# A change to a kernel

A Trainium2 kernel in raw Bass. Each change is traced through the code before it is run; then its result is given, and at the end why.

## The inputs

The reference program's inputs, by name, type and shape:

~~~text
x: float32 [4, 56, 56, 128]
L0_conv_ln1_w: float32 [128]
L0_conv_ln1_b: float32 [128]
L0_conv_w_qkv: float32 [128, 384]
L0_conv_b_qkv: float32 [384]
L0_conv_rpb: float32 [4, 49]
L0_conv_w_proj: float32 [128, 128]
L0_conv_b_proj: float32 [128]
L0_conv_ln2_w: float32 [128]
L0_conv_ln2_b: float32 [128]
L0_conv_w_fc1: float32 [128, 512]
L0_conv_b_fc1: float32 [512]
L0_conv_w_fc2: float32 [512, 128]
L0_conv_b_fc2: float32 [128]
L1_attn_Wq: float32 [128, 128]
L1_attn_bq: float32 [128]
L1_attn_Wk: float32 [128, 128]
L1_attn_bk: float32 [128]
L1_attn_Wv: float32 [128, 128]
L1_attn_bv: float32 [128]
L1_ffn_sigma: float32 [16]
L1_ffn_phi: float32 [4096, 16]
L1_ffn_M_u: float32 [4, 3, 128, 128]
L1_ffn_M_phi_plus: float32 [4, 16, 128, 128]
L1_ffn_M_phi_minus: float32 [4, 16, 128, 128]
L1_ffn_log_weights: float32 [4]
L1_ffn_gumbel: float32 [4]
~~~

## The kernel

This version passes the check below. Parts that the changes do not touch are left out, as marked.

~~~python
import concourse.bass as bass
from concourse import mybir
from concourse.alu_op_type import AluOpType as ALU
from contextlib import ExitStack
import numpy as np
F32 = mybir.dt.float32
BF16 = mybir.dt.bfloat16
I32 = mybir.dt.int32
ACT = mybir.ActivationFunctionType
NB, T, C, NH, HD = 4, 3136, 128, 4, 32
G = 98
TB = 112
NJ = 7
ROWS = NB * NJ
PW = 62
EPS = 1e-5
SC = HD ** -0.5
BIG = 1.0e30
FC, NCH, SLOTS = 28, 28, 784
TERMS = [(0, 0), (0, 1), (0, 2), (1, 0), (1, 1), (1, 2), (2, 0)]
KF = 16 * len(TERMS)
# ... lines 22 to 27 stand in the diff
    def tick(self, ins):
        self.n += 1
        ins.then_inc(self.sem, 1)
class Carver:
    def __init__(self, buf):
        self.buf, self.at = buf, 0
    def part(self, dims, parts=128):
        n = int(np.prod(dims))
        v = self.buf[0:parts, self.at:self.at + n]
        self.at += n
        if len(dims) == 2:
            return v.rearrange("p (a b) -> p a b", a=dims[0])
        if len(dims) == 3:
            return v.rearrange("p (a b c) -> p a b c", a=dims[0], b=dims[1])
        return v
def col_of(a):
    return a.rearrange("(p o) -> p o", o=1)
def row_of(a):
    return a.rearrange("(o p) -> o p", o=1).broadcast_to([128, a.shape[0]])
def spread_steps(plan, at, *events):
    plan.setdefault(at, []).extend(events)
MIDDLE = "q_mom m_mom c_mom u_mom m_norm c_norm u_norm p_mix".split()
def order_ab():
    first, rest, fill = {}, {}, {}
    def put(at, firsts="", rests="", fills="", n=0, half=0):
        for plan, kinds in ((first, firsts), (rest, rests), (fill, fills)):
            for k in kinds.split():
                spread_steps(plan, at, (k, 2 * n + half if k[2:] in ("mom", "norm") else n))
    for g in range(ROWS):
        b, i = g // NJ, g % NJ
        q0 = LEAD + NJ * (g - 2) - 2 if g > 1 else 3 * g
        put(q0, rests="q_mom", n=g)
        put(q0 + 1, rests="q_mom q_root", n=g, half=1)
        put(q0 + 2, rests="q_norm", n=g)
        put(q0 + 3, rests="q_norm", n=g, half=1)
        put(max(q0 + 4, LEAD + 3 + g if g < 3 else 0), rests="q_pre", n=g)
        put(q0 + 4, fills="q_turn", n=g)
        put(q0 + 5, firsts="q_xt", fills="q_qk", n=g)
        put(q0 + 6, firsts="q_keep", fills="q_value", n=g)
        put(q0 + 7, firsts="q_vadd", n=g)
        m0 = LEAD + NJ * g + 13
        put(m0, fills="m_proj", n=g)
# ... lines 70 to 84 left out
        a0 = LEAD + NT * b + 13 + 6 * NJ + 15
# ... lines 86 to 90 left out
        a1 = a0 + 3 + wait + (NJ, NJ, 4, 1)[b] * i
        put(a1 - (b == 3 and i > 0), rests="a_pre", n=g)
        put(a1, fills="a_apply", n=g)
        put(a1 + 1, firsts="a_add", rests="u_mom", n=g)
        put(a1 + 2, rests="u_mom u_root", n=g, half=1)
        put(a1 + 3 + wait, rests="u_norm", n=g)
        put(a1 + 4 + wait, rests="u_norm", n=g, half=1)
        if b == 0 and i in (3, 6):
            put(a1 + 5 + wait, rests="x_again", n=i // 4)
    put(LEAD + 10, rests="p_load")
    for i, at in enumerate((7, 8, 10, 11, 12, 14)):
        put(LEAD + at, rests="z_clear", n=i)
    put(LEAD + 16, rests="p_pick")
    put(LEAD + 17, rests="p_root")
    for i in range(4):
        put(LEAD + 14 + 4 * i, rests="x_load", n=i)
        put(LEAD + 56 + 4 * i, rests="x_load", n=4 + i)
    for c in range(9):
        u = LEAD + 16 + 14 * c
        for half in range(2):
            put(u + 4 * half, rests="p_fetch", n=2 * c + half)
            for i in range(2):
                put(u + 4 * half + i + 2, rests="p_mix", n=4 * c + 2 * half + i)
        put(u + 8, rests="p_sum", n=c)
        put(u + 9, fills="p_turn", n=c)
        for i in range(3):
            put(u + 10 + 2 * i, firsts="p_cast", n=3 * c + i)
        for i in range(2):
            put(u + 11 + 2 * i, firsts="p_rest", n=2 * c + i)
    p = LEAD + NT * 3 + 1
    put(p, rests="p_phi p_vload")
    for c in range(7):
        if c < 6:
            put(p + 3 + 6 * c, rests="p_vload", n=c + 1)
        for half in range(2):
            put(p + 4 + 6 * c + half, fills="p_vdft", n=2 * c + half)
        put(p + 6 + 6 * c, firsts="p_vf", n=c)
        for i in range(3):
            put(p + 7 + 6 * c + i, rests="p_cut", n=3 * c + i)
    f = LEAD + NT * 4 + 7
    put(f - 1, rests="f_rev")
    put(f - 1, rests="f_load", n=0)
    put(f - 1, rests="f_tables")
    put(f - 1, rests="f_load", n=1)
    for at, (w, i) in enumerate(SPECTRUM_ORDER):
        u = f + 1 if at < 2 else f + 3 + at // 2 if at < 60 else f + 33 + (at - 60) // 4
        if i < 2:
# ... lines 138 to 151 stand in the diff
            put(u, rests="w_load", n=x)
        if (w, i) in ((6, 5), (7, 5)):
            put(u, rests="t_load", n=w - 6)
        if w == 7 and i == 5:
            put(u, rests="u_load")
# ... lines 157 to 162 stand in the diff
    put(f + 29, rests="f_load", n=7)
    order = [("setup", 0)]
    tiles, done = NB * NT, []
    for u in range(max(max(first), max(rest), max(fill)) + 1):
        n = u - LEAD
        order += [("setup", i) for i, at in ((1, 2), (2, 6), (3, 11)) if u == at]
        tile = lambda *stages: [(k, n - lag) for lag, k in stages
                                if 0 <= n - lag < tiles and (k != "row" or (n - lag) % NJ == NJ - 1)]
        kept = tile((5, "keep"))
        order += tile((3, "inv")) + [x for x in kept if x not in done] + tile((7, "row")) + first.get(u, [])
        order += tile((4, "turn"), (3, "snorm"), (2, "prob"), (6, "out"), (3, "v_load"), (0, "scores"))
        parts = rest.get(u, [])
        gelu = [i + 1 for i, (k, _) in enumerate(parts) if k == "m_gelu"]
        if gelu and any(k == "q_norm" for k, _ in parts):
            done = tile((4, "keep"))
            parts = parts[:gelu[0]] + done + parts[gelu[0]:]
        cut = next((i + 1 for i, (k, _) in enumerate(parts) if k in MIDDLE), 0)
        order += parts[:cut] + tile((0, "smax")) + parts[cut:] + fill.get(u, [])
    return order
EMPTIED = {"q_turn": ("xtq q_xt",), "q_qk": ("q q_keep", "k q_keep"), "q_value": ("v q_vadd",), "m_proj": ("x1 m_add",),
           "m_turn": ("xtm m_xt",), "m_fc1": ("hid m_gelu", "hid m_gelu"), "m_fc1b": ("hid m_gelub", "hid m_gelub"),
           "m_fc2": ("x2 m_add2",), "m_cov": ("csum c_sum", "xta c_xt"), "a_kv": ("kvb a_kv",), "a_sum": ("kvs a_sum",),
           "a_apply": ("t2 a_add",), "p_turn": ("rest p_rest",), "p_vdft": ("vf p_vf",)}
def bank_table(order):
    at = {event: i for i, event in enumerate(order)}
    table, banks = {}, [(-1, None)] * 4
    for k, n in order:
        for f, by in enumerate(EMPTIED.get(k, ())):
            signal, event = by.split()
            if k == "p_vdft" and n % 2:
                table[k, n, f] = (table[k, n - 1, f][0], None)
                continue
            i = min(range(4), key=lambda i: banks[i][0])
            table[k, n, f] = (i, banks[i][1])
            by, done = {"m_fc1": (n, 4 * n + f + 1), "m_fc1b": (n, 4 * n + f + 3), "p_turn": (2 * n, 2 * n + 1),
                        "p_vdft": (n // 2, n // 2 + 1)}.get(k, (n, n + 1))
            banks[i] = (at[event, by], (signal, done))
    return table
class Front:
    def __init__(self, nc, ctx, D, S, chains):
        self.D, self.S = D, S
# ... lines 204 to 208 left out
        self.XR = sb("XR", [TB, 3 * NJ, 512])
# ... lines 210 to 217 left out
        self.XNu = [z.part([4, 128], TB) for _ in range(2)]
# ... lines 219 to 221 left out
        self.rs = [[z.part([4], TB) for _ in range(2)] for _ in range(4)]
        self.nb = [z.part([4], TB) for _ in range(2)]
# ... lines 224 to 256 left out
    def row(self, g):
        return self.XR[:, g % (3 * NJ), :]
    def rows(self, g):
        return self.row(g).rearrange("j (m c) -> j m c", m=4)
# ... lines 261 to 274 left out
    def tensor(self, e):
        S = self.S
        po = self.psum[6]
        for k, n in self.order:
            if k == "setup" and n == 0:
                e.wait_ge(S["d_first"], 16 * 5)
            elif k == "q_turn":
                e.wait_ge(S["xnq"], 2 * n + 2)
# ... lines 283 to 295 left out
            elif k == "scores":
                b, i, x = n // NT, n // 7 % 7, n % 7
                if x == 0:
                    e.wait_ge(S["q"], n // 7 + 1)
                    e.wait_ge(S["k"], NJ * b + min(i + 1, NJ - 1) + 1)
# ... lines 301 to 368 left out
            elif k == "a_kv":
                p = self.bank(e, k, n)
                e.wait_ge(S["csum"], NJ * n + NJ)
# ... lines 372 to 378 left out
            elif k == "a_apply":
                p = self.bank(e, k, n)
                e.wait_ge(S["xta"], n + 1)
                e.wait_ge(S["kvw"], 2 * (n // NJ) + 2)
# ... lines 383 to 408 left out
        S, D, col = self.S, self.D, self.col
# ... lines 410 to 418 left out
    def scalar(self, e):
        S, col = self.S, self.col
        for k, n in self.order:
            if k == "setup" and n == 0:
                self.load_columns(e)
                e.wait_ge(S["cleared"], 3)
                e.activation(col[0:TB, 15:16], self.XNc[0][:, 0, 128:129], ACT.Identity)
                e.wait_ge(S["d_first"], 16 * 5)
            elif k == "q_norm":
# ... lines 428 to 432 left out
                for m in (2 * h, 2 * h + 1):
                    ins = e.activation(self.XNq[g % 2][:, m, :], self.row(g)[:, 128 * m:128 * m + 128], ACT.Identity,
                                       bias=self.nb[g % 2][:, m:m + 1], scale=self.rs[0][g % 2][:, m:m + 1])
                ins.then_inc(S["xnq"], 1)
            elif k == "q_xt":
# ... lines 438 to 440 left out
                e.activation(self.XTq[n % 2], self.filled("q_turn", n)[:, 0:448], ACT.Identity, bias=col[:, 1:2],
                             scale=col[:, 0:1]).then_inc(S["xtq"], 1)
            elif k == "q_keep":
                b, i = n // NJ, n % NJ
# ... lines 445 to 450 left out
                e.activation(self.qT[b % 2][:, 448 * i:448 * i + 448].rearrange("c (x r w) -> c r x w", x=7, r=8),
                             p.rearrange("c (r x w) -> c r x w", r=8, x=7), ACT.Identity,
                             bias=col[:, 10:11], scale=-SC).then_inc(S["q"], 1)
# ... lines 454 to 459 left out
                e.activation(self.kP[b % 2][:, 3 + 8 * i:11 + 8 * i, 3:59], p.rearrange("c (r w) -> c r w", w=56),
                             ACT.Identity, bias=col[:, 3:4]).then_inc(S["k"], 1)
            elif k == "prob":
# ... lines 463 to 465 left out
                for j in range(2):
                    ins = e.activation(self.PB[n % 3][:, j, :], self.SB[n % 3][:, j, :], ACT.Exp,
                                       bias=self.mx[n % 4][:, j:j + 1], scale=-1.0,
# ... lines 469 to 477 left out
            elif k == "row":
# ... lines 479 to 484 left out
            elif k == "m_xt":
                if n == 0:
                    e.wait_ge(S["d_rest"], self.n_rest)
                e.wait_ge(S["tm"], n + 1)
                if n:
                    e.wait_ge(S["fc1"], 4 * n)
                e.activation(self.XTm, self.filled("m_turn", n)[:, 0:448], ACT.Identity, bias=col[:, 5:6],
                             scale=col[:, 4:5]).then_inc(S["xtm"], 1)
            elif k in ("m_gelu", "m_gelub"):
                if k == "m_gelu" and n >= 1:
                    e.wait_ge(S["fc2"], n)
                for f in (0, 1) if k == "m_gelu" else (2, 3):
                    e.wait_ge(S["fc1"], 4 * n + f + 1)
                    p = self.filled("m_fc1" if f < 2 else "m_fc1b", n, f % 2)
                    e.activation(self.HT[:, f, :], p[:, 0:448], ACT.Gelu, bias=col[:, 6 + f:7 + f]).then_inc(S["hid"], 1)
            elif k == "c_xt":
                e.wait_ge(S["tc"], n + 1)
                if n >= 8:
                    e.wait_ge(S["app"], n - 7)
                e.activation(self.XTa[n % 8], self.filled("m_cov", n, 1)[:, 0:448], ACT.Copy).then_inc(S["xta"], 1)
            elif k == "p_pick":
                e.wait_ge(S["pz"], 1)
                e.activation(self.tm[:, 4:8], self.tm[:, 0:4], ACT.Exp, accum_out=self.tm[:, 17:18]).then_inc(S["pexp"], 1)
            elif k == "p_cast":
                c, i = n // 3, n % 3
                wide = 512 if c < 8 else 384
                if i == 0:
                    e.wait_ge(S["mturn"], c + 1)
                else:
                    e.wait_ge(S["rest"], 2 * c + i)
                if c:
                    e.wait_ge(S[f"d_mo{i}"], 32 * c)
                src = self.filled("p_turn", c) if i == 0 else self.mr
                e.activation(self.mo[i][:, 0:wide], src[:, 0:wide], ACT.Copy).then_inc(S["cast"], 1)
            elif k == "p_root":
                for i in range(2):
                    if i == 0:
                        e.wait_ge(S["d_sg"], 16 * 4)
                    else:
                        e.wait_ge(S["root"], 1)
# ... lines 525 to 530 stand in the diff
                    e.wait_ge(S["root"], 2)
                else:
                    e.wait_ge(S["vcut"], n)
# ... lines 534 to 539 stand in the diff
        v.wait_ge(ch.sem, ch.n)
        for m in ms:
            ins = v.bn_aggr(self.mv[k][g % 2][:, m, :], self.st[:, m, :])
        ins.then_inc(self.S[f"var{k}"], 1)
        v.wait_ge(self.S[f"var{k}"], n + 1)
    def normed(self, v, k, n, x):
        g, ms = n // 2, (2 * (n % 2), 2 * (n % 2) + 1)
        if n % 2 == 0:
            v.wait_ge(self.S[f"rstd{k}"], g + 1)
        for m in ms:
            ins = v.tensor_scalar(x[:, m, 0:128], self.row(g)[:, 128 * m:128 * m + 128],
                                  self.mv[k][g % 2][:, m, 0:1], self.rs[k][g % 2][:, m:m + 1], ALU.subtract, ALU.mult)
        return ins
    def vector(self, v):
        S, ch = self.S, self.dve_steps
        for k, n in self.order:
            if k == "setup" and n == 0:
                v.wait_ge(S["cleared"], 3)
            elif k == "q_mom":
                g, h = n // 2, n % 2
                if h == 0 and g == 0:
                    v.wait_ge(S["d_xa"], 16)
                if h == 0 and g == 1:
                    v.wait_ge(S["d_xb"], 16)
                if h == 0 and g == 2:
                    v.wait_ge(S["d_xa"], 32)
                if h == 0 and g in (3, 7, 14):
                    v.wait_ge(S[f"d_x{g // NJ}"], 16 if g == 3 else 64)
                if h == 0 and g in (21, 25):
                    v.wait_ge(S["d_x3" if g == 21 else "d_xb"], 16 if g == 21 else 32)
                if h == 0 and g >= 2:
                    v.wait_ge(S["xnq"], 2 * g - 2)
                self.moments(v, 0, n)
            elif k == "q_vadd":
                if n == 0:
                    v.wait_ge(S["d_bv"], 16)
                if n >= 2:
                    v.wait_ge(S[f"d_vs{n % 2}"], 32 * (n // 2))
                v.wait_ge(S["vmm"], n + 1)
# ... lines 579 to 581 left out
            elif k == "smax":
# ... lines 583 to 589 left out
                for j in range(2):
                    ins = v.tensor_tensor_reduce(
                        out=self.SB[n % 3][:, j, :], in0=self.psum[2 + j][:, 0:140], in1=self.biasN[:, j, :],
                        scale=1.0, scalar=3.0e38, op0=ALU.add, op1=ALU.min,
# ... lines 594 to 598 left out
            elif k == "m_add":
                v.wait_ge(S["addp"], n + 1)
                v.wait_ge(S["proj"], n + 1)
                v.tensor_tensor(self.row(n), self.row(n), self.filled("m_proj", n)[0:TB, :], ALU.add).then_inc(S["x1"], 1)
# ... lines 603 to 609 left out
            elif k == "m_add2":
                v.wait_ge(S["addf"], n + 1)
                v.wait_ge(S["fc2"], n + 1)
                v.tensor_tensor(self.row(n), self.row(n), self.filled("m_fc2", n)[0:TB, :], ALU.add).then_inc(S["x2"], 1)
                v.wait_ge(S["x2"], n + 1)
            elif k == "c_norm":
                if n % 2 == 0 and n >= 4:
                    v.wait_ge(S["tc"], n // 2 - 1)
                self.normed(v, 2, n, self.XNc[n // 2 % 2]).then_inc(S["xnc"], 1)
            elif k == "c_sum":
                c, p = self.cs[n // NJ % 2][:, 0:129], self.filled("m_cov", n, 0)[:, 0:129]
                v.wait_ge(S["cov"], n + 1)
                if n % NJ == 0:
                    v.tensor_copy(c, p).then_inc(S["csum"], 1)
                else:
                    v.wait_ge(S["csum"], n)
                    v.tensor_tensor(c, c, p, ALU.add).then_inc(S["csum"], 1)
            elif k == "a_kv":
                p = self.filled(k, n)
                v.wait_ge(S["kvmm"], n + 1)
                kv, rb = self.kv, self.rowb
                if n:
                    v.wait_ge(S["app"], NJ * n)
                    v.wait_ge(S["addkv"], NJ * n)
                v.wait_ge(S["csum"], NJ * n + NJ)
                ch.tick(v.scalar_tensor_tensor(kv[:, 2, :], rb[:, 5, :], self.cs[n % 2][:, 128:129], p[:, 0:128], ALU.mult, ALU.add))
                v.scalar_tensor_tensor(kv[:, 3, :], rb[:, 5, :], float(T), p[:, 128:256], ALU.mult, ALU.add).then_inc(S["kvb"], 1)
                v.wait_ge(ch.sem, ch.n)
                v.tensor_tensor(kv[:, 2, :], kv[:, 2, :], self.wl1[:, 1, :], ALU.mult).then_inc(S["kv2"], 1)
                v.wait_ge(S["kvb"], n + 1)
                ch.tick(v.tensor_tensor(kv[:, 3, :], kv[:, 3, :], rb[:, 4, :], ALU.mult))
            elif k == "a_sum":
                p = self.filled(k, n)
                kv = self.kv
                v.wait_ge(ch.sem, ch.n)
                v.wait_ge(S["kvsum"], n + 1)
                v.tensor_tensor(kv[:, 3, :], kv[:, 3, :], p[:, 0:128], ALU.add).then_inc(S["kvs"], 1)
                v.wait_ge(S["kvs"], n + 1)
                v.tensor_tensor(kv[:, 2, :], kv[:, 3, :], self.wl1[:, 0, :], ALU.mult).then_inc(S["kvw"], 1)
                v.tensor_tensor(kv[:, 4, :], kv[:, 3, :], self.rowb[:, 3, :], ALU.mult).then_inc(S["kvw"], 1)
            elif k == "a_add":
                v.wait_ge(S["addkv"], n + 1)
# ... lines 652 to 658 stand in the diff
                self.normed(v, 3, n, self.XNu[g % 2]).then_inc(S["xnu"], 1)
            elif k == "p_pick":
                self.pick(v)
            elif k == "p_mix":
                self.mix(v, n)
            elif k == "p_sum" and n < 8:
                v.wait_ge(S["mixed"], 10 * n + 8)
                if n:
                    v.wait_ge(S["mturn"], n)
                v.tensor_tensor(self.dif, self.mp, self.mm, ALU.subtract).then_inc(S["mixed"], 1)
                v.wait_ge(S["mixed"], 10 * n + 9)
                v.tensor_tensor(self.mp, self.mp, self.mm, ALU.add).then_inc(S["mixed"], 1)
            elif k == "p_rest":
                c, i = n // 2, n % 2
                wide = 512 if c < 8 else 384
                v.wait_ge(S["cast"], 3 * c + i + 1)
                src = self.mr if i else self.filled("p_turn", c)
                v.tensor_tensor(self.mr[:, 0:wide], src[:, 0:wide], self.mo[i][:, 0:wide], ALU.subtract).then_inc(S["rest"], 1)
            elif k == "p_root":
                sg = self.sg
                for i in range(2):
                    s, r = sg[:, i:i + 1], sg[:, i + 1:i + 2]
                    v.wait_ge(S["sqrt"], i + 1)
                    ch.tick(v.tensor_scalar(sg[:, 3:4], r, 1e-30, None, ALU.max))
                    v.wait_ge(ch.sem, ch.n)
                    ch.tick(v.reciprocal(sg[:, 3:4], sg[:, 3:4]))
                    v.wait_ge(ch.sem, ch.n)
                    ch.tick(v.tensor_tensor(sg[:, 3:4], sg[:, 3:4], s, ALU.mult))
                    v.wait_ge(ch.sem, ch.n)
                    ch.tick(v.tensor_tensor(r, r, sg[:, 3:4], ALU.add))
                    v.wait_ge(ch.sem, ch.n)
                    v.tensor_scalar(r, r, 0.5, None, ALU.mult).then_inc(S["root"], 1)
            elif k in ("f_turn", "f_fold", "f_rotate"):
                self.spec.vector(v, k, n)
            elif k == "p_cut":
                c, i = n // 3, n % 3
                cs = slice(224 * c, 224 * c + 224)
                if i == 0:
                    v.wait_ge(S["vf"], c + 1)
# ... lines 698 to 707 left out
        S, ch, w, lg, tm, mk = self.S, self.dve_steps, self.D["wsel"], self.lg, self.tm, self.mk
# ... lines 709 to 720 left out
        ch.tick(v.reduce_max(tm[:, 16:17], y, mybir.AxisListType.X))
        v.wait_ge(ch.sem, ch.n)
        ch.tick(v.tensor_scalar(eq, y, tm[:, 16:17], None, ALU.is_ge))
        ch.tick(v.memset(tm[:, 20:21], 1.0))
        for i in range(4):
            v.wait_ge(ch.sem, ch.n)
            ch.tick(v.tensor_tensor(h[:, i:i + 1], eq[:, i:i + 1], tm[:, 20:21], ALU.mult))
            v.wait_ge(ch.sem, ch.n)
            ch.tick(v.tensor_tensor(tm[:, 20:21], tm[:, 20:21], h[:, i:i + 1], ALU.subtract))
        v.wait_ge(ch.sem, ch.n)
        ch.tick(v.tensor_tensor(w[:, 0:4], h, y, ALU.subtract))
        v.wait_ge(ch.sem, ch.n)
        ch.tick(v.tensor_tensor(w[:, 0:4], w[:, 0:4], y, ALU.add))
        ch.tick(v.tensor_scalar(w[:, 8:16], mk[:, 0, :], h[:, 0:1], None, ALU.mult))
        for i in range(1, 4):
            v.wait_ge(ch.sem, ch.n)
            ch.tick(v.scalar_tensor_tensor(w[:, 8:16], mk[:, i, :], h[:, i:i + 1], w[:, 8:16], ALU.mult, ALU.add))
        v.wait_ge(ch.sem, ch.n)
    def mix(self, v, n):
        S, w = self.S, self.D["wsel"]
        c, half, pair = n // 4, n // 2 % 2, n % 2
        wide = 1 if c == 8 and half else 2
        dst = (self.mp, self.mm)[half][:, 0:wide, :]
        for i in (2 * pair, 2 * pair + 1):
            ld, done = 8 * c + 4 * half + i, 10 * c + 4 * half + i
            v.wait_ge(S[f"d_ml{ld % 4}"], 16 * (ld // 4 + 1))
            if done:
                v.wait_ge(S["mixed"], done)
            if i == 0 and half == 0 and c:
                v.wait_ge(S["mturn"], c)
            src = self.ML[ld % 4][:, 0:wide, :]
            if i == 0:
                ins = v.tensor_scalar(dst, src, w[:, 0:1], None, ALU.mult)
            else:
                ins = v.scalar_tensor_tensor(dst, src, w[:, i:i + 1], dst, ALU.mult, ALU.add)
            ins.then_inc(S["mixed"], 1)
    def inverse_root(self, q, k, g):
        ch, mv, rs = self.pool_steps, self.mv[k][g % 2], self.rs[k][g % 2]
# ... lines 759 to 768 stand in the diff
            q.wait_ge(ch.sem, ch.n)
            ins = q.tensor_scalar(self.nb[g % 2], self.nb[g % 2], -1.0, None, ALU.mult)
        ins.then_inc(self.S[f"rstd{k}"], 1)
    def gpsimd(self, q):
        S, ch = self.S, self.pool_steps
        for k, n in self.order:
            if k == "setup" and n == 0:
                q.memset(self.biasN, BIG).then_inc(S["cleared"], 1)
                for i in range(2):
                    q.memset(self.XNc[i][:, :, 128:129], 1.0).then_inc(S["cleared"], 1)
                q.memset(self.PT[2], 0.0).then_inc(S["cleared"], 1)
                q.memset(self.ones, 1.0)
                ch.tick(q.memset(self.half, -0.5))
                q.wait_ge(S["d_rp"], 16)
                q.tensor_scalar(self.rp, self.rp, -1.0, None, ALU.mult).then_inc(S["cleared"], 1)
                q.memset(self.kP[0][:, :, :], 0.0).then_inc(S["kzero"], 1)
            elif k == "setup" and n == 1:
                q.wait_ge(S["d_first"], 16 * 5)
                q.tensor_scalar(self.col[:, 10:11], self.col[:, 2:3], -SC, None, ALU.mult).then_inc(S["qbias"], 1)
                for i in range(3):
                    ch.tick(q.memset(self.PN[i], 0.0))
            elif k == "setup" and n == 2:
                q.memset(self.kP[1][:, :, :], 0.0).then_inc(S["kzero"], 1)
            elif k in ("q_root", "m_root", "c_root", "u_root"):
                self.inverse_root(q, {"q_root": 0, "m_root": 1, "c_root": 2, "u_root": 3}[k], n)
            elif k == "snorm":
                q.wait_ge(S["inv"], n + 1)
                if n >= 3:
                    q.wait_ge(S["turn"], n - 2)
                r = self.mx[n % 4][:, 4:6].rearrange("p (j o) -> p j o", o=1).broadcast_to([128, 2, 140])
                if n == 0:
                    q.wait_ge(ch.sem, ch.n)
                q.tensor_tensor(self.inner(self.PN[n % 3]), self.PB[n % 3], r, ALU.mult).then_inc(S["pn"], 1)
            elif k == "q_pre":
                if n == 0:
                    q.wait_ge(S["d_rest"], self.n_rest)
                q.wait_ge(S["xnq"], 2 * n + 2)
                q.tensor_tensor(self.rows(n), self.rows(n), self.rowb[0:TB, 1:2, :].broadcast_to([TB, 4, 128]),
                                ALU.add).then_inc(S["addp"], 1)
            elif k == "m_mid":
                q.wait_ge(S["xnm"], 2 * n + 2)
                q.tensor_tensor(self.rows(n), self.rows(n), self.rowb[0:TB, 2:3, :].broadcast_to([TB, 4, 128]),
# ... lines 811 to 819 left out
            elif k == "a_ones":
                q.wait_ge(S["csum"], NJ * n + NJ)
# ... lines 822 to 824 left out
            elif k == "a_pre":
                q.wait_ge(S["xnc"], 2 * n + 2)
                q.wait_ge(S["kvw"], 2 * (n // NJ) + 2)
                q.tensor_tensor(self.rows(n), self.rows(n), self.kv[0:TB, 4:5, :].broadcast_to([TB, 4, 128]),
# ... lines 829 to 833 left out
    def load_x(self, e, b, J0, J1):
        s0 = NJ * (b % 3)
        return e.dma_start(self.XR[:, s0 + J0:s0 + J1, :].rearrange("p J (m c) -> p J m c", m=4), self.D["x"][b].rearrange(
            "r w c -> (r w) c").rearrange("(J m p) c -> p J m c", J=NJ, m=4)[:, J0:J1])
    @staticmethod
    def tokens(A, g):
        b, i = g // NJ, g % NJ
# ... lines 841 to 850 left out
    def setup(self, e, part):
        S, D = self.S, self.D
# ... lines 853 to 888 left out
        self.load_x(e, 0, 3, NJ).then_inc(S["d_x0"], 16)
    def sync(self, e):
        S, D = self.S, self.D
        for k, n in self.order:
            if k == "setup":
                self.setup(e, n)
            elif k == "q_vadd":
                b, i = n // NJ, n % NJ
# ... lines 897 to 902 left out
            elif k == "v_load":
# ... lines 904 to 908 left out
                if x == 0:
                    done = NJ * b + min(i + 1, NJ - 1) + 1
# ... lines 911 to 917 left out
            elif k == "a_add":
                e.wait_ge(S["t2"], n + 1)
                e.dma_start(self.tokens(D["T2"], n), self.rows(n)).then_inc(
                    S["d_t2a" if n < 4 else "d_t2b" if n < 7 else "d_t2" if n < 21 else "d_t2c"], 16)
            elif k == "u_norm" and n % 2:
                g = n // 2
                e.wait_ge(S["xnu"], n + 1)
                e.dma_start(self.tokens(D["Un"], g), self.XNu[g % 2]).then_inc(S[f"d_un{g % 2}"], 16)
            elif k == "x_load":
                b, i = 1 + n // 4, n % 4
                self.load_x(e, b, 2 * i, min(2 * i + 2, NJ)).then_inc(S[f"d_x{b}"], 16)
# ... lines 929 to 938 left out
            elif k == "p_fetch":
                c, half = n // 2, n % 2
                for i in range(4):
                    ld = 8 * c + 4 * half + i
                    if c < 8:
                        src = D[("M_pp", "M_pm")[half]][i, 2 * c:2 * c + 2]
                    else:
                        src = D["M_u"][i, 2 * half:min(3, 2 * half + 2)]
                    if ld >= 4:
                        was = ld - 4
                        e.wait_ge(S["mixed"], was + 1 + 2 * (was // 8))
                    e.dma_start(self.ML[ld % 4][:, 0:src.shape[0], :], src.rearrange("k d e -> d k e")).then_inc(S[f"d_ml{ld % 4}"], 16)
            elif k == "p_cast":
                c, i = n // 3, n % 3
                e.wait_ge(S["cast"], n + 1)
                if c < 8:
                    for par in range(2):
                        dst = D["Mbf"][par, i, 2 * c:2 * c + 2].rearrange("k (e d) -> e k d", d=128)
                        e.dma_start(dst, self.mo[i][:, 256 * par:256 * par + 256].rearrange("e (k d) -> e k d", k=2)
                                    ).then_inc(S[f"d_mo{i}"], 16)
                else:
                    for t in range(2):
                        wide = (2, 1)[t]
                        dst = D["MUd"][i, 2 * t:2 * t + wide].rearrange("k (e d) -> e k d", d=128)
                        e.dma_start(dst, self.mo[i][:, 256 * t:256 * t + 128 * wide].rearrange("e (k d) -> e k d", d=128)
                                    ).then_inc(S[f"d_mo{i}"], 16)
            elif k == "p_phi":
                e.wait_ge(S["scores"], 3 * NT)
                phv = D["phi"][0:3136].rearrange("(a j m) k -> j a m k", j=G, m=4)
                for a in range(8):
                    e.dma_start(self.ph[:, a, :].rearrange("j (m k) -> j m k", m=4), phv[:, a]).then_inc(S["d_phi"], 16)
            elif k == "p_vload":
                if n >= 2:
                    e.wait_ge(S["vmul"], 2 * n - 2)
                e.dma_start(self.vd[n % 2], D["c_vdft"][:, :, 224 * n:224 * n + 224]).then_inc(S[f"d_vd{n % 2}"], 16)
            elif k == "p_store":
                if n == 0:
                    e.wait_ge(S["vcut"], 7)
                i, t = n // 2, TERMS[n // 2][1]
# ... lines 978 to 984 stand in the diff
            elif k == "g_load":
                e.wait_ge(S["d_vb"], 16 * 28)
                e.wait_ge(S["d_ar"], 16 * 14)
                load_spectra(e, D, S, 0)
            elif k == "t_load":
                load_twiddles(e, D, S, n)
            elif k == "u_load":
                load_rows(e, D, S, 0)
FRONT_SIGNALS = ("""
    cleared kzero qbias scores lmax prob inv pn turn keep pv orow
    tq xnq xtq qmm q kmm k vmm v proj x1 addp xnm addf tm xtm fc1 hid fc2 x2 xnc cov tc
    csum kv1 kvmm kvb kv2 kvsum kvs kvw xta app addkv t2 xnu rstd0 rstd1 rstd2 rstd3 var0 var1 var2 var3
    pset pz pexp mixed mturn cast rest sqrt root vmul vf vcut d_sg
    d_rp d_xa d_xb d_x0 d_x1 d_x2 d_x3 d_first d_bv d_big d_rpb d_zero d_bias d_rest d_vs0 d_vs1 d_vc0 d_vc1 d_vc2 d_vc3
    d_t2 d_t2a d_t2b d_t2c d_un0 d_un1 d_pick d_phi d_ml0 d_ml1 d_ml2 d_ml3 d_mo0 d_mo1 d_mo2 d_vd0 d_vd1 d_vb d_ar
""").split()
SPECTRUM_PIECES = [(2, 3, 4, 0, 5, 1, 6, 7, 8, 9)] * (2 * NB)
SPECTRUM_ORDER = [(0, 0), (0, 1)] + [(w + (i < 2), i) for w in range(2 * NB) for i in SPECTRUM_PIECES[w]
                                     if w + (i < 2) < 2 * NB]
SPECTRUM_USE = {piece: i for i, piece in enumerate(SPECTRUM_ORDER)}
SPECTRUM_DONE = {(w, i): 8 * w + 1 + [j for j in SPECTRUM_PIECES[w] if j >= 2].index(i) for w in range(2 * NB) for i in range(2, 10)}
def load_weights(e, D, S, x):
    M = D["zone"][:, :].bitcast(BF16).rearrange("p (a x) -> p a x", a=2)
    n, part = x // 2, x % 2
    if x == 0:
        e.wait_ge(S["xnu"], 2 * ROWS)
    if x == 2:
        e.wait_ge(S["x2"], ROWS)
        for i in range(3):
            e.wait_ge(S[f"d_mo{i}"], 32 * 9)
    par, cs = n % 2, slice(8192 * (n // 2), 8192 * (n // 2) + 8192)
    for k in (range(4), range(4, 7))[part]:
        e.dma_start(M[k:KF:len(TERMS), par, cs], D["Mbf"][par, TERMS[k][0]][:, cs]).then_inc(S[f"d_m{n}"], 16)
    if part == 1:
        for r, tap in ((KF, par), (KF + 3, 2)):
            e.dma_start(M[r:r + 3, par, cs], D["MUd"][:, tap, cs]).then_inc(S[f"d_m{n}"], 16)
class Spectrum:
    def __init__(self, D, S, front):
        self.D, self.S, self.f, self.pool_steps = D, S, front, front.pool_steps
# ... lines 1024 to 1034 left out
        self.UA, self.UR, self.EV, self.OD = ([w.part([4, 256], G) for _ in range(2)] for _ in range(4))
# ... lines 1036 to 1045 left out
    def tensor(self, e, k, n):
        S = self.S
        if k == "f_turn":
            w, a = n // 2, n % 2
            if n == 0:
                e.wait_ge(S["lmax"], NB * NT)
                e.wait_ge(S["keep"], NB * NT)
                e.wait_ge(S["orow"], ROWS)
            if a == 0:
                e.wait_ge(S[f"d_u{w % 2}"], 32 * (w // 2 + 1) + 16 * (1 - w % 2))
            self.wait_slot(e, SPECTRUM_USE[w, a])
            p = self.slot(SPECTRUM_USE[w, a])
            src = (self.UR, self.UA)[a][w % 2]
# ... lines 1059 to 1085 left out
    def scalar(self, e, k, n):
        S = self.S
# ... lines 1088 to 1097 left out
        elif k == "f_part":
# ... lines 1099 to 1104 left out
            for t, src in ((self.PO, od), (self.PE, self.EV[n % 2])):
                for x in range(2):
                    for a in range(2):
                        ins = e.activation(t[:, x, a, :], src[:, 2 + a, :], ACT.Copy, scale=self.spin[:, 1 - x, a:a + 1])
                ins.then_inc(S["part"], 1)
    def vector(self, v, k, n):
        S = self.S
        if k == "f_turn":
            w, a = n // 2, n % 2
            if a == 0:
                v.wait_ge(S[f"d_u{w % 2}"], 32 * (w // 2 + 1) + 16 * (1 - w % 2))
                if w >= 2:
                    v.wait_ge(S["dft"], 8 * (w - 1))
            v.wait_ge(S["revmm"], n + 1)
            pv = self.slot(SPECTRUM_USE[w, a])[0:G, :].rearrange("p (a x) -> p a x", a=2)
            ev, od, ua, ur = (x[w % 2] for x in (self.EV, self.OD, self.UA, self.UR))
            if a == 0:
                v.tensor_tensor(ev[:, 0:2, :], ua[:, 0:2, :], pv, ALU.add)
                v.tensor_tensor(od[:, 0:2, :], ua[:, 0:2, :], pv, ALU.subtract).then_inc(S["evod"], 1)
                return
            v.tensor_tensor(ev[:, 2:4, :], ur[:, 0:2, :], pv, ALU.add)
            v.tensor_tensor(od[:, 2:4, :], pv, ur[:, 0:2, :], ALU.subtract).then_inc(S["evod"], 1)
        elif k == "f_fold":
            w, ev, od = n, self.EV[n % 2], self.OD[n % 2]
            v.wait_ge(S["evod"], 2 * w + 2)
            if w:
                v.wait_ge(S["dft"], SPECTRUM_DONE[w - 1, 5])
            v.tensor_tensor(self.fold[:, 0, 0], ev[:, 0:2, :], ev[:, 2:4, :], ALU.add)
            v.tensor_tensor(self.fold[:, 0, 1], ev[:, 0:2, :], ev[:, 2:4, :], ALU.subtract)
            v.tensor_tensor(self.fold[:, 1, 0], od[:, 0:2, :], od[:, 2:4, :], ALU.subtract)
            v.tensor_tensor(self.fold[:, 1, 1], od[:, 0:2, :], od[:, 2:4, :], ALU.add).then_inc(S["folded"], 1)
        elif k == "f_rotate":
            v.wait_ge(S["folded"], n + 1)
            for t, z, s1, op in ((self.PO, self.OD[n % 2], 1, ALU.add), (self.PE, self.EV[n % 2], 2, ALU.subtract)):
                v.wait_ge(S["part"], 2 * n + (2 if t is self.PE else 1))
                for x, s in ((1, s1), (0, 0)):
                    for a in range(2):
                        ins = v.scalar_tensor_tensor(z[:, 2 * x + a, :], z[:, a, :], self.spin[:, s, a:a + 1], t[:, x, a, :],
                                                     ALU.mult, op if s == 0 else ALU.subtract)
                ins.then_inc(S["rotated"], 1)
    def sync(self, e, k, n):
        S, D = self.S, self.D
        if k == "f_rev":
            e.wait_ge(S["d_t2"], 16 * 14)
            e.wait_ge(S["xnu"], 42)
            e.wait_ge(S["pv"], NB * NT)
# ... lines 1151 to 1169 stand in the diff
            e.dma_start(D["Ud"][:, b, 3136 * blk:3136 * blk + 3136], self.U[blk].rearrange("d s m r -> d (s m r)")
                        ).then_inc(S[f"d_ud{blk}"], 16)
SPECTRUM_SIGNALS = "d_once d_u0 d_u1 d_ud0 d_ud1 revmm evod folded part rotated dft fu".split()
def load_spectra(e, D, S, c):
    return e.dma_start(D["V"][c % 2].rearrange("k a (h x) -> k (a h) x", h=2),
                       D["VbD"][:, :, :, 2 * c:2 * c + 2, :].rearrange("a h k c x -> k (a h) (c x)")).then_inc(S[f"d_v{c % 2}"], 16)
def load_rows(e, D, S, c):
    if c in (0, 14):
        e.wait_ge(S["d_ud0" if c == 0 else "d_ud1"], 16 * NB)
    if c >= 2:
        e.wait_ge(S["u7"], 2 if c == 2 else c + 1)
    e.dma_start(D["UL1" if c == 1 else "UL"].rearrange("d b s x -> d b (s x)"), D["Ud"][:, :, FC * 8 * c:FC * 8 * c + FC * 8]
                ).then_inc(S["d_once" if c == 1 else "d_ul"], 16)
def load_twiddles(e, D, S, c):
    return e.dma_start(D["TW"][c % 2].rearrange("p a s -> p (a s)"), row_of(D["c_tw"][c].rearrange("a s -> (a s)"))
                       ).then_inc(S[f"d_tw{c % 2}"], 16)
class Filters:
    STAGES = 2 * NCH
    def __init__(self, nc, ctx, D, S, chains):
        self.D, self.S, self.pool_steps = D, S, chains["pool"]
        sb = lambda name, shape, dt=F32: ctx.enter_context(nc.sbuf_tensor(name, shape, dt))
        self.banks = D["banks"]
        self.M = D["zone"][:, :].bitcast(BF16)[0:KT].rearrange("p (a e d) -> p a e d", a=2, e=128)
        self.Gm = sb("Gm", [128, 2, 224, 64])
        self.V, self.TW, self.UL = D["V"], D["TW"], D["UL"]
        self.U7 = [sb(f"U7{i}", [128, FC, 56]) for i in range(3)]
        self.YS = sb("YS", [128, 14, 128])
        D["UL1"] = self.YS.rearrange("p a x -> p (a x)")[:, 0:NB * FC * 8].rearrange("d (b s x) -> d b s x", b=NB, s=FC)
    @staticmethod
    def order():
        out = [("load", 0, 0), ("load", 1, 0), ("load", 2, 0)] + [("filter", 0, i) for i in range(32)]
        last = Filters.STAGES - 1
        for s in range(last + 1):
            P = s // 4
            if s % 4 == 0 and P + 1 < NCH // 2:
                out += [("v_load", P + 1, 0), ("load", 2 * P + 3, 0)]
            if s % 4 == 3 and 2 * P + 4 < NCH:
                out.append(("load", 2 * P + 4, 0))
# ... lines 1208 to 1221 left out
        S = self.S
# ... lines 1223 to 1276 left out
        S = self.S
# ... lines 1278 to 1289 left out
        S = self.S
# ... lines 1291 to 1295 left out
        S, D = self.S, self.D
# ... lines 1297 to 1309 left out
        S, ch = self.S, self.pool_steps
# ... lines 1311 to 1337 left out
        S, D = self.S, self.D
# ... lines 1339 to 1393 left out
class Inverse:
    def __init__(self, nc, ctx, D, S, chains):
        self.D, self.S, self.steps = D, S, chains["dve"]
# ... lines 1397 to 1413 left out
    def wait_bank(self, e, kind, t):
        i = INVERSE_USES.index((kind, t)) - 8
        if i >= 0:
            k, u = INVERSE_USES[i]
            name, n = {"two": ("half", u + 1), "four": ("gh", u + 1), "odd": ("rows", 2 * u + 1), "mirror": ("rows", 2 * u + 2),
# ... lines 1419 to 1437 left out
        S = self.S
# ... lines 1439 to 1470 left out
        S = self.S
# ... lines 1472 to 1477 left out
        S = self.S
# ... lines 1479 to 1491 left out
        ins = v.tensor_tensor(yc[:, k, hs], yl[:, :, 0, :, k], yl[:, :, 1, :, 1 - k], op)
# ... lines 1493 to 1498 left out
    def vector(self, v):
        S, w, ch = self.S, self.D["wsel"], self.steps
# ... lines 1501 to 1506 left out
        for t in range(17):
# ... lines 1508 to 1522 left out
            if t < 16:
# ... lines 1524 to 1529 left out
                v.tensor_tensor(sc[:, 0], self.bank("odd", t), self.GH[:, 0, :], ALU.add).then_inc(S["rows"], 1)
                v.wait_ge(S["idft"], INVERSE_DONE["mirror", t])
                v.wait_ge(S["gh"], t + 1)
                v.tensor_tensor(sc[:, 1], self.bank("mirror", t), self.GH[:, 1, :], ALU.add).then_inc(S["rows"], 1)
                v.wait_ge(S["rows"], 2 * t + 2)
# ... lines 1535 to 1550 left out
    def sync(self, e):
        S, D = self.S, self.D
        for n in range(8):
# ... lines 1554 to 1561 left out
            for name, count, rows in ((("turned", 4 * n + 4, slice(0, 4)),) if n < 7 else
# ... lines 1563 to 1565 left out
                for k in range(2):
                    e.dma_start(out_rows(self.out, n, k)[:, rows], self.RN[n % 2][:, k, rows]).then_inc(S[f"d_o{n % 2}"], 16)
        e.wait_ge(S["d_o0"], 32 * 4)
        e.wait_ge(S["d_o1"], 32 * 3 + 96)
INVERSE_SIGNALS = "yc idft half gh rows tdif tmm turned kept d_rn0 d_rn1 d_o0 d_o1".split()
# ... lines 1571 to 1575 left out
        S = {n: ctx.enter_context(nc.semaphore(n)) for n in names}
# ... lines 1577 to 1689 left out
~~~

## The check

Each version is built for the chip and then run in the instruction-level simulator with its race detector on. The run must end, and the outputs must be finite and agree with the reference within bounds. A version can fail by a data race, a semaphore race, a deadlock, NaN or inf, wrong values, a read of memory that it has not written, or a refusal by the build. The simulator fills memory that was never written with NaN and refuses most reads of bytes that still belong to an earlier tile. The race detector takes semaphore waits and drains, with what follows from them, as order. Queue order serves between TensorE's matmuls and transposes, except in the row-tile case below; on another engine it does not order a compute instruction's write after an earlier compute instruction's read, whatever the distance. It also counts as data races, when nothing orders them, two engines on one PSUM bank and 32-partition quadrant, reads included; two matmuls from different row tiles of one tiling mode into one bank and quadrant; and two Pool instructions in which different Q7 cores both read or both write the same 16 partitions, the cores being counted from each operand's start partition. A wait on an engine's compute instruction covers its earlier compute instructions. Most reads of SBUF or PSUM bytes last written under another tensor's name are refused, padding included.

## Change 1, to the kernel above

~~~diff
--- before.py
+++ after.py
@@ -22,6 +22,7 @@
 KT = KF + 6
 NT = 49
 LEAD = 11
+LATE = 3 * NJ
 class Chain:
     def __init__(self, sem):
         self.sem, self.n = sem, 0
@@ -138,14 +139,15 @@
             put(u, rests="" if w else "f_turn", firsts="f_turn" if w else "", n=2 * w + i)
             if i == 1:
                 if w == 0:
-                    put(u, rests="f_fold f_part")
-                    put(u + 1, rests="f_rotate")
+                    put(u, rests="f_fold")
                 if w + 2 < 6:
                     put(u, rests="f_load", n=w + 2)
         else:
             put(u, rests="f_dft", n=8 * w + i - 2)
             if w + 1 < 2 * NB:
                 put(u, rests={7: "f_fold", 8: "f_part", 9: "f_rotate"}.get(i, ""), n=w + 1)
+            if w == 0:
+                put(u, rests={3: "f_part", 5: "f_rotate"}.get(i, ""))
         if w % 2 and i in (5, 9):
             put(u, rests="f_store", n=w - 1 + (i == 9))
         for x in {(5, 5): (1,), (5, 9): (4, 5)}.get((w, i), ()):
@@ -157,6 +159,8 @@
     for i in range(14):
         put(f + 8 + i, rests="p_store", n=i)
     put(f + 24, rests="g_load")
+    put(f + 25, rests="f_early", n=6)
+    put(f + 27, rests="f_early", n=7)
     put(f + 28, rests="f_load", n=6)
     for x, at in ((2, 13), (3, 16), (6, 19), (7, 22), (0, 29)):
         put(f + at, rests="w_load", n=x)
@@ -525,6 +529,16 @@
                     e.activation(self.sg[:, i + 1:i + 2], self.sg[:, i:i + 1], ACT.Sqrt).then_inc(S["sqrt"], 1)
             elif k in ("f_dft", "f_part"):
                 self.spec.scalar(e, k, n)
+            elif k == "u_norm" and n >= 2 * LATE:
+                g, h = n // 2, n % 2
+                if h == 0:
+                    e.wait_ge(S["rstd3"], g + 1)
+                    e.wait_ge(S["xnu"], 2 * g)
+                    e.wait_ge(S[f"d_un{g % 2}"], 16 * (g // 2))
+                for m in (2 * h, 2 * h + 1):
+                    ins = e.activation(self.XNu[g % 2][:, m, :], self.row(g)[:, 128 * m:128 * m + 128], ACT.Identity,
+                                       bias=self.nb[g % 2][:, m:m + 1], scale=self.rs[3][g % 2][:, m:m + 1])
+                ins.then_inc(S["xnu"], 1)
             elif k == "p_vf":
                 e.wait_ge(S["vmul"], 2 * n + 2)
                 if n == 0:
@@ -534,6 +548,8 @@
                 e.activation(self.vf, self.filled("p_vdft", 2 * n)[0:64, 0:224], ACT.Copy, scale=self.sg[0:64, 2:3]).then_inc(S["vf"], 1)
     def moments(self, v, k, n):
         ch, g, ms = self.dve_steps, n // 2, (2 * (n % 2), 2 * (n % 2) + 1)
+        if k == 3 and g >= LATE + 2 and n % 2 == 0:
+            v.wait_ge(self.S["rstd3"], g - 1)
         for m in ms:
             ins = v.bn_stats(self.st[:, m, :], self.row(g)[:, 128 * m:128 * m + 128])
         ch.tick(ins)
@@ -652,7 +668,7 @@
                 v.wait_ge(S["app"], n + 1)
                 v.tensor_tensor(self.row(n), self.row(n), self.filled("a_apply", n)[0:TB, :], ALU.add).then_inc(S["t2"], 1)
                 v.wait_ge(S["t2"], n + 1)
-            elif k == "u_norm":
+            elif k == "u_norm" and n < 2 * LATE:
                 g = n // 2
                 if n % 2 == 0 and g >= 2:
                     v.wait_ge(S[f"d_un{g % 2}"], 16 * (g // 2))
@@ -759,10 +775,14 @@
         q.wait_ge(self.S[f"var{k}"], 2 * g + 2)
         if k == 0 and g >= 2:
             q.wait_ge(self.S["xnq"], 2 * g - 2)
+        late = k == 3 and g >= LATE
+        if late:
+            q.wait_ge(self.S["xnq"], 2 * ROWS)
+            q.wait_ge(self.S["xnu"], 2 * g - 2)
         ch.tick(q.tensor_scalar(rs, mv[:, :, 1], EPS, None, ALU.add))
         q.wait_ge(ch.sem, ch.n)
         ins = q.tensor_tensor(rs, rs, self.half[0:TB, :], ALU.pow)
-        if k == 0:
+        if k == 0 or late:
             ch.tick(ins)
             q.wait_ge(ch.sem, ch.n)
             ch.tick(q.tensor_tensor(self.nb[g % 2], mv[:, :, 0], rs, ALU.mult))
@@ -978,7 +998,7 @@
                 for q in (n % 2, n % 2 + 2):
                     e.dma_start(D["VbD"][q % 2, q // 2, i:KF:len(TERMS)].rearrange("k c x -> k (c x)"),
                                 self.vp[t][16 * q:16 * q + 16, :]).then_inc(S["d_vb"], 16)
-            elif k in ("f_rev", "f_tables", "f_load", "f_store"):
+            elif k in ("f_rev", "f_tables", "f_early", "f_load", "f_store"):
                 self.spec.sync(e, k, n)
             elif k == "w_load":
                 load_weights(e, self.D, self.S, n)
@@ -1151,19 +1171,21 @@
             e.dma_start(self.rev[:, :], D["c_rev"]).then_inc(S["d_u0"], 16)
         elif k == "f_tables":
             e.dma_start(self.F, D["c_fwd"]).then_inc(S["d_once"], 16)
-        elif k == "f_load":
+        elif k in ("f_load", "f_early"):
             b, mp = n // 2, n % 2
             rows = lambda x: D["Un"][b, 392 * x:392 * x + 392, 256 * mp:256 * mp + 256].rearrange("(a p) x -> p a x", p=G)
             if n == 0:
                 e.wait_ge(S["d_un0"], 16 * 11)
                 e.wait_ge(S["d_un1"], 16 * 10)
             if n == 6:
-                e.wait_ge(S["d_un0"], 16 * 14)
-                e.wait_ge(S["d_un1"], 16 * 14)
+                e.wait_ge(S["d_un0"], 16 * (13 if k == "f_early" else 14))
+                e.wait_ge(S["d_un1"], 16 * (12 if k == "f_early" else 14))
             if n >= 2:
                 e.wait_ge(S["evod"], 2 * (n - 2) + 2)
-            e.dma_start(self.UA[n % 2], rows(0)).then_inc(S[f"d_u{n % 2}"], 16)
-            e.dma_start(self.UR[n % 2], rows(1)).then_inc(S[f"d_u{n % 2}"], 16)
+            if n < 6 or k == "f_early":
+                e.dma_start(self.UA[n % 2], rows(0)).then_inc(S[f"d_u{n % 2}"], 16)
+            if k == "f_load":
+                e.dma_start(self.UR[n % 2], rows(1)).then_inc(S[f"d_u{n % 2}"], 16)
         elif k == "f_store":
             b, blk = n // 2, n % 2
             e.wait_ge(S["fu"], 16 * b + 8 + 4 * blk + 4)
~~~

### Trace

1. Hunks in order.
- `LATE = 3 * NJ`: 21, so rows g=21..27 (batch 3).
- Order: `f_part` and `f_rotate` of w=0 move from f+1 and f+2 to pieces (0,3) and (0,5). `f_early` n=6,7 is added at f+25 and f+27.
- Scalar: a new `u_norm` branch for n>=42 touches XNu, row, nb, rs[3], xnu, rstd3, d_un.
- `moments`: a new rstd3 wait for k=3, g>=23.
- Vector: `u_norm` is limited to n<42.
- Pool `inverse_root`: for late rows, waits on xnq and xnu, and nb is also formed.
- Sync: dispatch of `f_early`; UA of w=6,7 loads early, UR in `f_load`; semaphores d_u0, d_u1, d_un0, d_un1, evod.

2. Moved `f_part`/`f_rotate`. SPECTRUM_ORDER begins (0,0),(0,1),(0,2),(0,3),(0,4),(1,0),(0,5),(1,1),(0,6). With f+3+at//2: (0,3) has at=3, f+4; (0,5) has at=6, f+6; (0,6) has at=8, f+7. So the order is fold f+1, part f+4, rotate f+6, piece 6 at f+7. Does an earlier piece need the rotated data? `f_fold` waits `SPECTRUM_DONE[w - 1, 5]`, which makes pieces 2..5 the fold's users, and there are four fold planes. Rotation overwrites EV/OD only after `v.wait_ge(S["folded"], n + 1)`. Fold and part both only read EV/OD; rotation waits part 1 and 2. The f_dft waits on TensorE and the waits at the head of `f_part` are left out; the printed lines agree with the new places. `f_part` 1 and `f_rotate` 1 come at pieces (0,8) and (0,9), so single PO/PE keeps its order.

3. Scalar `u_norm`, first trip g=21. It waits rstd3>=22, xnu>=42, d_un1>=160. Odd rows before 21 are 1..19, ten stores, 160: XNu[1] has been read out. g=22 waits d_un0>=176: even rows 0..20, eleven stores. g=27 waits d_un1>=208: 1..25, thirteen. Could two engines' xnu increments mix? Vector makes exactly 42, and the first scalar increment follows `e.wait_ge(S["xnu"], 2 * g)` with 42. That closes it. The store waits `xnu` n+1 with n odd, for example 44 for g=21, which is scalar's second increment.

4. Its operands. `row(g)` was last written by vector's a_add; moments read it, var3 goes to Pool, and Pool's rstd3 goes to scalar, so the write is ordered. Scale is rs[3], bias is nb, both [112,1] slices in SBUF. The formula scale*x+bias with nb = -mean*rs equals (x-mean)*rs. The Trainium skill's ScalarE page gives an ACTIVATE as `func(scale * in + bias)` with per-partition operands, so it is legal.

5. Pool late path. `ch.tick(ins)` applies to the pow, a wait follows, nb = mean*rs is ticked, a wait follows, then times -1 carries rstd3. One increment per instruction. rs[3][g%2] was read by row g-2: g=21 needs vector's row 19, `xnu >= 40`; g=23 needs scalar's row 21, `xnu >= 44`. Both are exactly 2g-2. nb was last read by q_norm, covered by `xnq >= 56`, and by late row g-2 through the same xnu wait. Can xnq 56 deadlock? The last q_root (g=27) sits at q0+1 = 11+175-2+1 = 185; the first late u_root is near 233. It is far earlier, so no.

6. mv[3][g%2]. Vector formerly waited rstd3 in `normed`, which protected mv from overwriting; late rows lose that. For g=21 and 22 the previous users 19 and 20 still pass through `normed` on vector. For g=23 the new `v.wait_ge(self.S["rstd3"], g - 1)` is 22, meaning root 21 has ended, including its read of mv[:,:,0]. g=27 waits 26, root 25. Closed. The second half needs no further wait, as the first half made it on the same queue.

7. Order of the late chain. With a0 = 11+147+13+42+15 = 228 and wait 0 (its lines are left out), a1 = 231+i. u_root 21 is at 233, u_norm 21 at 234 and 235, u_mom 23 at 234 and 235, u_root 23 at 235. At 235 the row-21 norm is put before the row-23 root, as the g loop is ascending. u_mom 23 at 234 needs root 21 at 233. Every wait points backward, so no cycle appears.

8. `f_early` 6 at f+25 = 214+25 = 239. It waits evod>=10, d_un0>=208 (even rows to 24), d_un1>=192 (odd rows to 23). Does sync stand before a store it waits for? Store 24 is at 231+3+4 = 238. Independently of the hidden `wait`: in the starting code `f_load` 6 at 242 needs row 27's store at or before 242, and batch 3 steps by one per row, so row 24 is at or before 239. Puts of the g loop come first within a unit. Evod 10 comes from f_turn (4,1), at=37, f+21. `f_early` 7 at 241 needs evod 12, from (5,1), at=47, f+26 = 240. The norms of rows 25 and 26 are stored at 239 and 240, ahead of it. No deadlock is found.

9. Are four rows enough for `rows(0)`? Un is read at 0..391 with 512 columns, that is four 128-channel tokens per Un row; 784 such rows make 3136 tokens. Each g supplies 448 tokens, 112 Un rows, if `tokens` is linear; its body is left out. phi's `"(a j m) k"` with j=98, m=4 uses the same numbering. Rows 21..24 then cover 0..447, and 391 falls in row 24. Could a mixed count satisfy 208 early? Store 26 needs XNu[0], whose scalar write waits d_un0>=208 itself. Likewise store 25 follows d_un1>=192. The counts are therefore full ones.

10. UA and the d_u totals. UA[0]'s earlier reader is w=4; evod 10 follows vector's adds and, through revmm, TensorE's read. UA[1] waits evod 12 for w=5. The consumer wants for w=6: 32*4+16 = 144; increments are 16 for rev plus 32 for each of w=0,2,4, and 16+16 from early and late. For w=7: 128 = 3*32+32. The two loads share d_u, but the consumer waits for the whole total, so the Trainium skill's DMA warning about a shared semaphore passing early does not bite. The w=4 wait (112) is behind evod 10, so the early increment cannot meet it. UR still waits d_un0 and d_un1 at 224 through `f_load` 6.

11. Zone reuse. XNu, rs, nb are carved from z and weight loads overwrite `zone`. `load_weights` x=0 waits xnu>=56, which now means scalar's last read of rs and nb, and behind it Pool's rstd3 28. XNu's store reads end before `f_load` 6 at f+28, ahead of w_load 0 at f+29. nb now lives longer than before: would x=2 at f+13, which waits only x2 and d_mo, hit it? nb is carved directly after rs, whose last member rs[3] already had to survive to the last u_norm. A boundary exactly between them is possible only by coincidence; the carver's start is left out.

12. The riskiest new access is the early UA load of Un, closed by `16 * (13 if k == "f_early" else 14)` and its d_un1 partner, given linear tokens. Next are scalar's XNu writes, closed by the d_un wait. The moved rotation and nb's place rest partly on unseen lines. No fault was found; the forecast is a pass.

Verdict before the run: it passes the check (chance of passing: 80 in 100).

### Result

The version passed the check. It also gave the right result on a Trainium2 chip.

## Why change 1 passed

A near version deadlocked:

~~~text
DeadlockException: Deadlock detected!
simulate(): machine quiescent with 10 timeline(s) still parked — deadlock:
  Core 0: DVE is stuck at I-14583 (EventSemaphore, just before kernel.py:1142): d_u0 (Sem209) is 128 and must be >= 144. Everything found on this core that adds to it has run; SP I-17319 (DMACopy, kernel.py:1188) is the last in program order.
  Core 0: PE is stuck at I-7497 (EventSemaphore, just before kernel.py:1080): d_u0 (Sem209) is 128 and must be >= 144. Everything found on this core that adds to it has run; SP I-17319 (DMACopy, kernel.py:1188) is the last in program order.
[cut]
~~~

From that version to this one:

~~~diff
--- before.py
+++ after.py
@@ -999,5 +999,5 @@
                     e.dma_start(D["VbD"][q % 2, q // 2, i:KF:len(TERMS)].rearrange("k c x -> k (c x)"),
                                 self.vp[t][16 * q:16 * q + 16, :]).then_inc(S["d_vb"], 16)
-            elif k in ("f_rev", "f_tables", "f_load", "f_store"):
+            elif k in ("f_rev", "f_tables", "f_early", "f_load", "f_store"):
                 self.spec.sync(e, k, n)
             elif k == "w_load":
~~~

The split load is the easiest place to break. For w=6 the passing version issues two d_u0 increments of 16 from two places: `f_early` loads UA, `f_load` loads UR. The consumer's target, `32 * (w // 2 + 1) + 16 * (1 - w % 2)`, is 32*4+16 = 144: 16 from `f_rev`, 32 each for w=0, 2, 4 (112), then 16+16.

The line that keeps this whole is the sync dispatch `elif k in ("f_rev", "f_tables", "f_early", "f_load", "f_store"):`. The near version lacks `"f_early"` there. The order still holds the event, but no branch of that chain takes it, so sync issues nothing for it, and `if n < 6 or k == "f_early":` keeps UA out of `f_load` 6. d_u0 stops at 112+16 = 128. The message says exactly this: "d_u0 (Sem209) is 128 and must be >= 144", with every adder run. DVE and PE both park on it.

With the increments complete, the early read is guarded by d_un0 >= 16*13 and d_un1 >= 16*12, and UA's reuse by `evod`. That four rows (21 to 24) supply `rows(0)` rests on `tokens`, whose body is left out; the passing run supports it. The deciding rule, that a wait needs its full count, comes from the code and the message.

The trace in hindsight. The forecast was right. Step 10 decided it: its count of 144 as 16+96+16+16 is the balance the near version misses by 16; step 1 noted the dispatch of `f_early`, though no later step returned to it.

Steps 2, 7, 9 and 11 rested on left-out lines: the waits at the head of `f_part`, the value of `wait`, the body of `tokens` and the carver's start. The pass settles, in the simulator, that rotation at its new place, four rows for `rows(0)` and nb's place in the zone raise no fault; the stated chip result was also right.

To carry over. When one load of a pair moves to a new event kind, check that the issuing engine's dispatch accepts the new name, and recount the semaphore's increments from both places against the consumer's total.
